# A change to a kernel

A Trainium2 kernel in raw Bass. Each change is traced through the code before it is run; then its result is given, and at the end why.

## The inputs

The reference program's inputs, by name, type and shape:

~~~text
L0_attn_inp: float32 [4, 2048, 512]
L0_attn_W_in: float32 [512, 2048]
L0_attn_conv_w: float32 [4, 1, 1024]
L0_attn_conv_b: float32 [1024]
L0_attn_W_x: float32 [1024, 32]
L0_attn_W_dt: float32 [1024, 1024]
L0_attn_b_dt: float32 [1024]
L0_attn_W_out: float32 [1024, 512]
L0_attn_A: float32 [1024, 16]
L0_attn_D: float32 [1024]
L0_ffn_W_r: float32 [512, 512]
L0_ffn_W_k: float32 [512, 512]
L0_ffn_W_v: float32 [512, 512]
L0_ffn_mu_r: float32 [512]
L0_ffn_mu_k: float32 [512]
~~~

## The kernel

This version passes the check below. Parts that the changes do not touch are left out, as marked.

~~~python
from contextlib import ExitStack
import concourse.bass as bass
from concourse import mybir
F32 = mybir.dt.float32
F32R = mybir.dt.float32r
ALU = mybir.AluOpType
ACT = mybir.ActivationFunctionType
P = 128
BATCH, SEQ, DM = 4, 2048, 512
DI, DS, KC = 1024, 16, 4
EPS = 1e-5
NB = DM // P
ND = DI // P
PAD_L, PAD_R = 1, 2
FT = 512
FJ = FT // P
FC = SEQ // FT
NX = FC
T = 256
TJ = T // P
# ... lines 21 to 33 stand in the diff
    mixer = hT_pad is not None
    x_v = x_in.rearrange("b (c j p) d -> (b c) p j d", c=FC, p=P)
    out_v = out.rearrange("b (c j p) d -> (b c) p j d", c=FC, p=P)
    with ExitStack() as ctx:
        def sb(n, shape, dt=F32):
            return ctx.enter_context(nc.sbuf_tensor(f"{name}_{n}", shape, dt))
        def sem(n):
            return ctx.enter_context(nc.semaphore(f"{name}_{n}"))
        ident = sb("ident", [P, P])
        w_hi = sb("w_hi", [P, 3, NB, DM], F32R)
        w_lo = sb("w_lo", [P, 3, NB, DM], F32R)
        mu = sb("mu", [P, 2, NB])
        half = sb("half", [P, FJ])
# ... lines 47 to 68 left out
        ps_kr = [ctx.enter_context(nc.psum_tensor(f"{name}_ps_kr{n}", [P, 512], F32)) for n in range(2)]
        ps_v = [ctx.enter_context(nc.psum_tensor(f"{name}_ps_v{n}", [P, 512], F32)) for n in range(FJ)]
        ps_t = [ctx.enter_context(nc.psum_tensor(f"{name}_ps_t{n}", [P, 512], F32)) for n in range(2)]
# ... lines 72 to 77 left out
        s_st = sem("ln_chain")
# ... lines 79 to 106 left out
        def over_chunks(eng, prologue, body):
            if prologue:
                prologue()
            with eng.Fori(0, BATCH - 1) as b:
                for c in range(FC):
                    body(b, c, FC * b + c, 0)
            for c in range(FC):
                body(BATCH - 1, c, FC * (BATCH - 1) + c, FC - c)
# ... lines 115 to 117 left out
        def _(sp):
            sp.dma_start(x[:, 0], x_v[0]).then_inc(s_x[0], 16)
            for n, w in enumerate((w_r, w_k, w_v)):
                sp.dma_start(w_nat[n], w.rearrange("(o p) c -> p o c", p=P)).then_inc(s_w, 16)
# ... lines 122 to 124 left out
            for c in range(1, NX):
                if c == NX - 1:
                    sp.wait_ge(s_wt, 3 * NB)
                sp.dma_start(x[:, c], x_v[c]).then_inc(s_x[c], 16)
            if mixer:
                sp.wait_ge(s_pad, 1)
                for b in range(BATCH):
                    sp.dma_start(hT_pad[:, :, b * ROW:b * ROW + PAD_L], zpad[:, :, 0:PAD_L],
                                 allow_slow_non_contiguous=True).then_inc(s_ht, 16)
                    sp.dma_start(hT_pad[:, :, (b + 1) * ROW - PAD_R:(b + 1) * ROW], zpad[:, :, 0:PAD_R]).then_inc(s_ht, 16)
                sp.dma_start(hT_pad[:, :, BATCH * ROW:], zpad[:, :, :]).then_inc(s_ht, 16)
            pads = (2 * BATCH + 1) * 16 if mixer else 0
            def body(b, c, i, left):
                sp.wait_ge(s_xs if mixer else s_x1, i + 1)
                sp.dma_start(out_v[i], x[:, c]).then_inc(s_out, 16)
                if left == 0:
                    sp.wait_ge(s_out, 16 * (i + 1))
                    sp.dma_start(x[:, c], x_v[i + NX]).then_inc(s_x[c], 16)
                if mixer:
                    sp.wait_ge(s_t2c, NB * (i + 1))
                    sp.dma_start(hT_pad[:, :, bass.ds(ROW * b + PAD_L + c * FT, FT)], h2T[:, :, 0:FT]).then_inc(s_ht, 16)
            over_chunks(sp, None, body)
            sp.wait_ge(s_out, 16 * BATCH * FC)
            if mixer:
                sp.wait_ge(s_ht, pads + 16 * BATCH * FC)
        @block.gpsimd
        def _(pool):
            nc.gpsimd.memset(ident[:, :], 0.0).then_inc(s_id, 1)
            nc.gpsimd.memset(half[:, :], -0.5).then_inc(s_id, 1)
# ... lines 154 to 158 left out
            def power(which, k):
                pool.wait_ge(s_ve, k + 1)
                nc.gpsimd.tensor_tensor(rstd[:, which], ve[:, which], half[:, :], ALU.pow).then_inc(s_rs, 1)
# ... lines 162 to 168 left out
            def prologue():
                power(0, 0)
                shift(0, 0)
                power(0, 1)
                shift(1, 1)
                power(0, 2)
            def body(b, c, i, left):
# ... lines 176 to 185 left out
        def _(act):
# ... lines 187 to 225 left out
            def prologue():
                act.wait_ge(s_id, 3)
                copy_xhT(0, 0, True)
                copy_weights()
                high_xk(0)
                high_xr(0)
                copy_k(0)
                copy_xhT(1, 1, False)
                high_xk(1)
                copy_r(0, range(FJ))
                high_xr(1)
            def body(b, c, i, left):
# ... lines 238 to 256 left out
        def _(dve):
            V = nc.vector
# ... lines 259 to 312 left out
            def body(b, c, i, left):
# ... lines 314 to 319 left out
                for j in range(FJ):
                    ins = V.scalar_tensor_tensor(out=x[:, c, j, :], in0=rt[:, j, :], scalar=0.25,
# ... lines 322 to 341 left out
        def _(pe):
            M = nc.tensor
            def turn_weights():
                for g in range(3 * NB):
# ... lines 346 to 349 left out
                    for o in range(NB):
                        ins = M.transpose(ps_t[g % 2][:, o * P:(o + 1) * P],
                                          w_nat[g // NB][:, o, (g % NB) * P:(g % NB + 1) * P], ident[:, :])
                    ins.then_inc(s_wt, 1)
            def turn(i, src, ready, done, copied_before):
                pe.wait_ge(ready, FJ * (i + 1))
                for f in range(NB):
                    copied_before(f)
                    for j in range(FJ):
                        ins = M.transpose(ps_t[f % 2][:, j * P:(j + 1) * P], src[:, j, f * P:(f + 1) * P], ident[:, :])
                    ins.then_inc(done, 1)
            def turn1(i):
                def bank(f):
                    if f >= 2:
                        pe.wait_ge(s_tc, NB * i + f - 1)
                    elif mixer and not (isinstance(i, int) and i < 3):
                        pe.wait_ge(s_t2c, NB * (i - 2))
                    elif not (isinstance(i, int) and i == 0):
                        pe.wait_ge(s_tc, NB * i)
                turn(i, hx, s_hx, s_t, bank)
            def turn2(i):
                def bank(f):
                    if f >= 2:
                        pe.wait_ge(s_t2c, NB * i + f - 1)
                    elif isinstance(i, int) and i >= BATCH * FC - 2:
                        pe.wait_ge(s_tc, NB * BATCH * FC)
                        if i == BATCH * FC - 1:
                            pe.wait_ge(s_t2c, NB * i)
                    else:
                        pe.wait_ge(s_tc, NB * (i + 3))
                turn(i, h2, s_h2, s_t2, bank)
            def bank_free(n, first):
                if not (first and n < 2):
                    pe.wait_ge(s_kre, n - 1)
            def split_product(ps, terms):
                last = len(terms) - 1
                for n, (a_hi, a_lo, b_hi, b_lo) in enumerate(terms):
                    M.matmul(ps, a_hi, b_lo, start=(n == 0), stop=False)
                    M.matmul(ps, a_hi, b_hi, start=False, stop=False)
                    ins = M.matmul(ps, a_lo, b_hi, start=False, stop=(n == last))
                return ins
            def k_products(i):
                pe.wait_ge(s_xk, i + 1)
                for d in range(NB):
                    bank_free(2 * NB * i + d, isinstance(i, int) and i == 0 and d < 2)
                    o = slice(d * P, (d + 1) * P)
                    ins = split_product(ps_kr[d % 2][:, :], [
                        (w_hi[:, 1, f, o], w_lo[:, 1, f, o], xk_hi[:, f, :], xk_lo[:, f, :]) for f in range(NB)])
                    ins.then_inc(s_kr, 1)
            def r_products(i):
                pe.wait_ge(s_xr, i + 1)
                for j in range(FJ):
                    bank_free(2 * NB * i + NB + j, False)
                    t = slice(j * P, (j + 1) * P)
                    ins = split_product(ps_kr[j % 2][:, :], [
                        (xr_hi[:, f, t], xr_lo[:, f, t], w_hi[:, 0, f, :], w_lo[:, 0, f, :]) for f in range(NB)])
                    ins.then_inc(s_kr, 1)
            def v_products(i, c):
# ... lines 408 to 412 left out
                for j in range(FJ):
                    t = slice(j * P, (j + 1) * P)
                    ins = split_product(ps_v[j][:, :], [
                        (ka_hi[:, d, t], ka_lo[:, d, t], w_hi[:, 2, d, :], w_lo[:, 2, d, :]) for d in range(NB)])
                    ins.then_inc(s_v, 1)
            def prologue():
                pe.wait_ge(s_id, 3)
                turn1(0)
                pe.wait_ge(s_w, 5 * 16)
                turn_weights()
                k_products(0)
                turn1(1)
                r_products(0)
            def body(b, c, i, left):
# ... lines 427 to 437 left out
def mixer_phase(nc, hT_pad, xs_in, w_in, conv_w, conv_b, w_x, w_dt, b_dt, w_out, a_mat, d_vec, bc_dram, out):
    xs_v = xs_in.rearrange("b (c j p) d -> (b c) p j d", c=MC, p=P)
    out_v = out.rearrange("b (c j p) d -> (b c) p j d", c=MC, p=P)
    LAST = BATCH * MC - 1
    with ExitStack() as ctx:
        def sb(n, shape):
            return ctx.enter_context(nc.sbuf_tensor(f"mx_{n}", shape, F32))
        def sem(n):
            return ctx.enter_context(nc.semaphore(f"mx_{n}"))
# ... lines 447 to 450 left out
        w_out_sb = sb("w_out", [P, ND, DM])
# ... lines 452 to 454 left out
        a_sb = sb("a", [P, ND, DS])
        d_sb = sb("d", [P, ND])
        hst = sb("hst", [P, ND, DS])
        hT = sb("hT", [P, 2, NB, TH])
        u = sb("u", [P, 2, ND, T])
        ct = sb("ct", [P, 2, T])
        en = sb("en", [P, 2, T])
# ... lines 462 to 477 stand in the diff
        s_wv = sem("vectors_loaded")
        s_wp = sem("weights_loaded")
        s_mean = sem("w_in_mean")
        s_cen = sem("w_in_centred")
        s_prep = sem("weights_scaled")
        s_ht = [sem(f"hT_loaded{n}") for n in range(2)]
        s_pi = sem("input_in_psum")
# ... lines 485 to 495 stand in the diff
        s_bl = [sem(f"b_loaded{n}") for n in range(NG)]
        s_cl = [sem(f"c_loaded{n}") for n in range(NG)]
        s_abs = sem("dt_abs")
        s_rl = sem("dt_relu")
        s_en = sem("dt_exp")
        s_sp = sem("dt_log")
        s_dl = sem("delta_ready")
        s_du = sem("du_ready")
# ... lines 504 to 513 stand in the diff
        s_g = sem("gated")
        s_x = sem("xs_loaded")
        s_o = sem("out_ready")
        s_out = sem("out_stored")
        s_rst = sem("state_zeroed")
# ... lines 519 to 559 stand in the diff
            if sequence:
                sequence(0)
            body(0, 0)
            body(1, 1)
            with eng.Fori(1, MC // 2) as c2:
                for par in range(2):
                    body(2 * c2 + par, par)
            with eng.Fori(1, BATCH) as b:
                if sequence:
                    sequence(b)
                with eng.Fori(0, MC // 2) as c2:
                    for par in range(2):
                        body(MC * b + 2 * c2 + par, par)
            if epilogue:
                epilogue()
        @block.sync
        def _(sp):
            def load_hT(b, c, par):
                sp.dma_start(hT[:, par], hT_pad[:, :, bass.ds(ROW * b + T * c, TH)]).then_inc(s_ht[par], 16)
            def spread(g, dst, done, first):
                rows = bc_dram[first + SG * g:first + SG * (g + 1), :].rearrange("s t -> (s t)")
                sp.dma_start(dst[:, g].rearrange("p s t -> p (s t)"),
                             rows.unsqueeze(0).to_broadcast([P, SG * T])).then_inc(done[g], 16)
            def store_bc(i):
                sp.wait_ge(s_bc, 16 * (i + 1))
                sp.dma_start(bc_dram[:, :], bc[:, :]).then_inc(s_bcd, 16)
                sp.wait_ge(s_bcd, 16 * (i + 1))
            def chunk(i, par, b_next, c_next):
                if not is0(i):
                    sp.wait_ge(s_out, 16 * i)
                sp.dma_start(xo[:, :, :], xs_v[i]).then_inc(s_x, 16)
                store_bc(i + 1)
# ... lines 592 to 603 stand in the diff
                sp.dma_start(w_in_sb[:, :, columns], w_in[:, columns].rearrange("(f p) n -> p f n", p=P)).then_inc(s_w[half], 16)
            for dst, src in (
                (cw[:, :, :], conv_w.rearrange("k o (f p) -> p (k o) f", p=P)),
                (cb[:, :], conv_b.rearrange("(f p) -> p f", p=P)),
                (bdt[:, :], b_dt.rearrange("(f p) -> p f", p=P)),
                (d_sb[:, :], d_vec.rearrange("(f p) -> p f", p=P)),
                (a_sb[:, :, :], a_mat.rearrange("(f p) n -> p f n", p=P)),
            ):
                sp.dma_start(dst, src, allow_slow_non_contiguous=True).then_inc(s_wv, 16)
            load_hT(0, 0, 0)
            for dst, src in ((w_x_sb, w_x), (w_dt_sb, w_dt), (w_out_sb, w_out)):
                sp.dma_start(dst[:, :, :], src.rearrange("(f p) n -> p f n", p=P)).then_inc(s_wp, 16)
# ... lines 616 to 625 left out
            with sp.Fori(1, MC // 2 - 1) as c2:
                for par in range(2):
                    chunk(2 * c2 + par, par, 0, 2 * c2 + 2 + par)
            last_pair(0)
            with sp.Fori(1, BATCH) as b:
                with sp.Fori(0, MC // 2 - 1) as c2:
                    for par in range(2):
                        chunk(MC * b + 2 * c2 + par, par, b, 2 * c2 + 2 + par)
                last_pair(b)
            sp.wait_ge(s_out, 16 * (LAST + 1))
        @block.gpsimd
        def _(pool):
            G = nc.gpsimd
            G.memset(ident[:, :], 0.0).then_inc(s_id, 1)
            G.memset(mean_w, 1.0 / DM).then_inc(s_id, 1)
# ... lines 641 to 651 stand in the diff
                    if g == 0:
                        pool.wait_ge(s_dl, ND * i + b + 1)
                        G.tensor_tensor(du[:, b % 2, :], dl[:, b % NL, :], u[:, par, b, :], ALU.mult).then_inc(s_du, 1)
                    if b == 0:
                        pool.wait_ge(s_bl[g], 16 * (i + 1))
                    if g == 0:
                        pool.wait_ge(s_du, ND * i + b + 1)
                    if not (is0(i) and n < NM):
# ... lines 660 to 669 stand in the diff
            def tap0(c, cp, b):
                act.wait_ge(s_pi, ND * c + b + 1)
                A.activation(u[:, cp, b, :], bank("in", b, c, cp)[:, 0:T], ACT.Identity, scale=cw[:, 0, b:b + 1],
                             bias=cb[:, b:b + 1]).then_inc(s_c0, 1)
            def conv_tanh(c, cp, b):
# ... lines 675 to 681 stand in the diff
                    act.wait_ge(s_bcd, 16 * c)
                A.activation(bc[:, :], bank("bc", 0, c, cp)[0:2 * DS, 0:T], ACT.Copy).then_inc(s_bc, 16)
            def relu(c, cp, b):
                ps = bank("dt", b, c, cp)[:, 0:T]
                act.wait_ge(s_pd, ND * c + b + 1)
                if b % 2 == 0 and not (is0(c) and b == 0):
                    act.wait_ge(s_dl, ND * c + b)
                A.activation(en[:, b % 2, :], ps, ACT.Abs, bias=bdt[:, b:b + 1]).then_inc(s_abs, 1)
                A.activation(dl[:, b % NL, :], ps, ACT.Relu, bias=bdt[:, b:b + 1]).then_inc(s_rl, 1)
            def exp_neg(c, b):
                act.wait_ge(s_abs, ND * c + b + 1)
                A.activation(en[:, b % 2, :], en[:, b % 2, :], ACT.Exp, scale=-1.0).then_inc(s_en, 1)
            def log(c, pair):
                act.wait_ge(s_en, ND * c + 2 * pair + 2)
                A.activation(en[:, :, :], en[:, :, :], ACT.Ln, bias=1.0).then_inc(s_sp, 1)
            def gate_tanh(c, cp, b):
                act.wait_ge(s_pz, ND * c + b + 1)
                if b >= 2 or not is0(c):
                    act.wait_ge(s_g, ND * c + b - 1)
# ... lines 701 to 713 stand in the diff
                    if AT["dt"][b] + RELU < 0:
                        relu(0, 0, b)
                    if AT["dt"][b] + EXP < 0:
                        exp_neg(0, b)
                    if b % 2 and LOG_AT[b // 2] < 0:
                        log(0, b // 2)
                A.preload_act_table_set("exp_and_others")
            def body(i, par):
                for n in range(NU):
                    b, g = divmod(n, NG)
# ... lines 724 to 758 stand in the diff
            V = nc.vector
            def weights():
                dve.wait_ge(s_wv, 16 * 5)
                V.tensor_scalar(cw[:, :, :], cw[:, :, :], 0.5, None, ALU.mult).then_inc(s_prep, 1)
                V.tensor_scalar(cb[:, :], cb[:, :], 0.5, None, ALU.mult).then_inc(s_prep, 1)
                for c in range(2 * DI // 512):
                    dve.wait_ge(s_mean, c + 1)
                    for f in range(NB):
                        w = w_in_sb[:, f, 512 * c:512 * (c + 1)]
                        ins = V.tensor_tensor(w, w, ps_m[c % 2][:, :], ALU.subtract)
                    ins.then_inc(s_cen, 1)
                dve.wait_ge(s_prep, 2)
            def conv(c, cp, b, step):
                q = u[:, cp, b, :]
                if step == 1:
                    dve.wait_ge(s_c0, ND * c + b + 1)
                else:
# ... lines 776 to 854 stand in the diff
                    for b, s in due(AT["in"], n, i, TAP):
# ... lines 856 to 864 stand in the diff
                    scans(i, n, 0)
                    for step in steps[1]:
                        step()
# ... lines 868 to 886 stand in the diff
            M = nc.tensor
            def evacuated(kind, b, c):
                if kind == "in":
                    pe.wait_ge(s_cq, ND * c + b + 1)
                elif kind == "bc":
# ... lines 892 to 902 stand in the diff
                    else:
# ... lines 904 to 915 stand in the diff
                    pe.wait_ge(s_ht[cp], 8 * (c - cp) + 16)
                ps = bank("in", b, c, cp)
                for f in range(NB):
                    ins = M.matmul(ps[:, 0:TH], w_in_sb[:, f, b * P:(b + 1) * P], hT[:, cp, f, :],
                                   start=(f == 0), stop=(f == NB - 1))
                ins.then_inc(s_pi, 1)
            def gate_product(c, cp, b):
                bank_free("gate", b, c)
                ps = bank("gate", b, c, cp)
                for f in range(NB):
                    ins = M.matmul(ps[:, 0:T], w_in_sb[:, f, DI + b * P:DI + (b + 1) * P], hT[:, cp, f, PAD_L:PAD_L + T],
                                   start=(f == 0), stop=(f == NB - 1))
                ins.then_inc(s_pz, 1)
            def bc_product(c, cp):
                bank_free("bc", 0, c)
                pe.wait_ge(s_u, ND * (c + 1))
                for k in range(ND):
                    ins = M.matmul(bank("bc", 0, c, cp)[0:2 * DS, 0:T], w_x_sb[:, k, :], u[:, cp, k, :],
                                   start=(k == 0), stop=(k == ND - 1))
                ins.then_inc(s_pb, 1)
            def dt_products(c, cp, b, ks):
                if ks[0] == 0:
                    bank_free("dt", b, c)
                    pe.wait_ge(s_u, ND * (c + 1))
                for k in ks:
                    ins = M.matmul(bank("dt", b, c, cp)[:, 0:T], w_dt_sb[:, k, b * P:(b + 1) * P],
# ... lines 942 to 967 stand in the diff
                pe.wait_ge(s_id, 3)
                for c in range(2 * DI // 512):
                    pe.wait_ge(s_w[512 * c // DI], 16)
                    if c >= 2:
                        pe.wait_ge(s_cen, c - 1)
                    for f in range(NB):
                        ins = M.matmul(ps_m[c % 2][:, :], mean_w, w_in_sb[:, f, 512 * c:512 * (c + 1)],
                                       start=(f == 0), stop=(f == NB - 1))
                    ins.then_inc(s_mean, 1)
                for kind, b in first_order:
                    if kind == "in":
                        input_product(0, 0, b)
                    elif kind == "bc":
                        pe.wait_ge(s_wp, 16 * 3)
                        bc_product(0, 0)
                    else:
                        dt_products(0, 0, b, range(ND))
# ... lines 985 to 992 stand in the diff
                    for b, s in due(AT["bc"], n, i):
                        bc_product(i + s, (par + s) % 2)
                    for b, s in due(AT["gate"], n, i):
                        gate_product(i + s, (par + s) % 2, b)
                    for b, s in due(AT["in"], n, i):
                        input_product(i + s, (par + s) % 2, b)
                    for b, s in due(AT["dt0"], n, i):
                        dt_products(i + s, (par + s) % 2, b, range(DT_EARLY))
                    if n >= SUM_LAG:
                        sum_states(i, n - SUM_LAG)
# ... lines 1003 to 1014 stand in the diff
    x2 = nc.dram_tensor("x2_scratch", (BATCH, SEQ, DM), F32).ap()
    hT_pad = nc.dram_tensor("hT_scratch", (P, NB, BATCH * ROW + TAIL), F32).ap()
    bc_dram = nc.dram_tensor("bc_scratch", (2 * DS, T), F32).ap()
# ... lines 1018 to 1023 left out
def kernel(**inputs):
# ... lines 1025 to 1029 left out
    for name in _INS:
        a = np.ascontiguousarray(inputs[name])
        arrays[f"in_{name}"] = a
        args.append(nc.dram_tensor(f"in_{name}", a.shape, mybir.dt.from_np(a.dtype), kind="ExternalInput").ap())
    args.append(nc.dram_tensor("out_dram", (BATCH, SEQ, DM), F32, kind="ExternalOutput").ap())
# ... lines 1035 to 1037 left out
~~~

## The check

Each version is built for the chip and then run in the instruction-level simulator with its race detector on. The run must end, and the outputs must be finite and agree with the reference within bounds. A version can fail by a data race, a semaphore race, a deadlock, NaN or inf, wrong values, a read of memory that it has not written, or a refusal by the build. The simulator fills memory that was never written with NaN and refuses most reads of bytes that still belong to an earlier tile. The race detector takes semaphore waits and drains, with what follows from them, as order. Queue order serves between TensorE's matmuls and transposes, except in the row-tile case below; on another engine it does not order a compute instruction's write after an earlier compute instruction's read, whatever the distance. It also counts as data races, when nothing orders them, two engines on one PSUM bank and 32-partition quadrant, reads included; two matmuls from different row tiles of one tiling mode into one bank and quadrant; and two Pool instructions in which different Q7 cores both read or both write the same 16 partitions, the cores being counted from each operand's start partition. A wait on an engine's compute instruction covers its earlier compute instructions. Most reads of SBUF or PSUM bytes last written under another tensor's name are refused, padding included.

## Change 1, to the kernel above

~~~diff
--- before.py
+++ after.py
@@ -21,13 +21,14 @@
 TH = T + PAD_L + PAD_R
 MC = SEQ // T
 SG = 4
+SD = 2
 NG = DS // SG
 NU = NG * ND
 NH = 8
 NM = 2
 NL = 4
-NA = 2
-NP = 4
+NA = 3
+NP = 3
 ROW = SEQ + PAD_L + PAD_R
 TAIL = T + TH
 def ffn_phase(nc, name, x_in, w_r, w_k, w_v, mu_r, mu_k, out, hT_pad=None):
@@ -462,16 +463,16 @@
         dl = sb("dl", [P, NL, T])
         du = sb("du", [P, 2, T])
         zs = sb("zs", [P, 2, T])
-        gy = sb("gy", [P, 2, T])
+        yd = sb("yd", [P, 2, T])
+        gy = sb("gy", [P, ND, T])
         bs = sb("bs", [P, NG, SG, T])
         cs = sb("cs", [P, NG, SG, T])
         bc = sb("bc", [2 * DS, T])
-        da = sb("da", [P, NA, SG, T])
         dbu = sb("dbu", [P, NM, SG, T])
         hp = sb("hp", [P, NH, SG, T])
         xo = sb("xo", [P, TJ, DM])
         ps_y = [ctx.enter_context(nc.psum_tensor(f"mx_ps_y{n}", [P, 512], F32)) for n in range(2)]
-        ps_o = [ctx.enter_context(nc.psum_tensor(f"mx_ps_o{n}", [P, DM], F32)) for n in range(TJ)]
+        ps_da = [ctx.enter_context(nc.psum_tensor(f"mx_ps_da{n}", [P, SD, T], F32)) for n in range(NA)]
         ps_m = [ctx.enter_context(nc.psum_tensor(f"mx_ps_m{n}", [P, 512], F32)) for n in range(NP)]
         s_id = sem("ident_made")
         s_w = [sem(f"w_in_loaded{n}") for n in range(2)]
@@ -485,11 +486,12 @@
         s_pz = sem("gate_in_psum")
         s_pb = sem("bc_in_psum")
         s_pd = sem("dt_in_psum")
-        s_po = sem("out_blocks_summed")
+        s_po = sem("out_steps_summed")
         s_c0 = sem("conv_tap0")
         s_cv = sem("conv_steps")
         s_cq = sem("conv_ready")
-        s_ct = sem("conv_tanh")
+        s_th = sem("conv_tanh")
+        s_ct = sem("conv_sigmoid")
         s_u = sem("u_ready")
         s_bc = sem("bc_copied")
         s_bcd = sem("bc_stored")
@@ -504,10 +506,11 @@
         s_m1 = sem("dbu_ready")
         s_da = sem("da_ready")
         s_sc = sem("scanned")
-        s_m2 = sem("hc_ready")
-        s_pr = sem("pairs_added")
+        s_kd = sem("psum_state_kept")
+        s_st = sem("sbuf_state_kept")
+        s_m2 = sem("psum_states_times_c")
+        s_pr = sem("sbuf_states_times_c")
         s_r = sem("states_summed")
-        s_st = sem("state_kept")
         s_zt = sem("z_tanh")
         s_zs = sem("zs_ready")
         s_yd = sem("yd_ready")
@@ -519,41 +522,44 @@
         block = ctx.enter_context(nc.Block())
         mean_w = hp[:, 0, 0, 0:P]
         AT = {
-            "in": [n - NU for n in (0, 2, 5, 7, 10, 12, 15, 17)],
-            "bc": [27 - NU],
+            "in": [n - NU for n in range(2, 2 * ND + 2, 2)],
+            "bc": [23 - NU],
             "dt": [NG * b - 2 * NG - 2 for b in range(ND)],
-            "gate": [NG * b + 1 for b in range(ND)],
+            "gate": [NG * b + 3 for b in range(ND)],
         }
         AT["dt0"] = [n - 1 for n in AT["dt"]]
         DT_EARLY = 4
         YG_AT = [NG * b + NG + 4 for b in range(ND)]
-        OUT_AT = [n + 2 for n in YG_AT]
-        EVAC_AT = [OUT_AT[-1] + 1]
-        TAP, TANH, SILU = 2, 3, 3
-        GATE, COPY = 2, 2
-        RELU, EXP, ADD = 2, 2, 0
-        LOG_AT = [AT["dt"][b] + 3 for b in range(1, ND, 2)]
-        PAIR_LAG, SUM_LAG = 3, 4
-        PAIRED = [n % NG != 0 for n in range(NU)]
+        AT["out"] = [YG_AT[-1] + 5 + 2 * j for j in range(TJ)]
+        EVAC_AT = [at + 2 for at in AT["out"]]
+        TAP, TANH, SILU = 1, 3, 4
+        GATE_TANH, GATE, COPY = 1, 2, 1
+        RELU, EXP, ADD, GATED = 1, 1, 1, 3
+        LOG_AT = [AT["dt"][b] + 2 for b in range(1, ND, 2)]
+        KEEP_LAG, PAIR_LAG, SUM_LAG = 2, 2, 4
+        DA_BANK = [p % NA for p in range(2 * NU - 1)] + [1]
+        def is0(i):
+            return isinstance(i, int) and i == 0
         def due(units, n, i, lag=0):
             shifts = (1, 0) if is0(i) else (1, 0, -1)
             return [(b, s) for s in shifts for b, at in enumerate(units) if at + lag == n - NU * s]
-        def is0(i):
-            return isinstance(i, int) and i == 0
+        def due_after(units, n, lag=0):
+            return [b for b, at in enumerate(units) if at + lag == NU + n]
         order = []
         for n in range(NU):
-            for kind, units in (("bc", "bc"), ("gate", "gate"), ("in", "in"), ("dt", "dt0")):
-                order += [(kind, b, s) for b, s in due(AT[units], n, 0)]
-        order.append(("skip", 0, 0))
+            for kind, units in (("out", "out"), ("bc", "bc"), ("gate", "gate"), ("in", "in"), ("dt", "dt0")):
+                order += [(kind, b, s) for b, s in due(AT[units], n, 1)]
         first_order = [(kind, b) for kind, units in (("in", "in"), ("bc", "bc"), ("dt", "dt0"))
                        for b, at in enumerate(AT[units]) if at < 0]
+        assert len(order) % NP == 0 and len(first_order) % NP == 0
         def shift(kind, b):
-            return 1 if AT["dt0" if kind == "dt" else kind][b] < 0 else 0
+            at = AT["dt0" if kind == "dt" else kind][b]
+            return 1 if at < 0 else -1 if at >= NU else 0
         def bank(kind, b, c, cp):
             s = shift(kind, b)
-            if is0(c) and s:
+            if is0(c) and s == 1:
                 return ps_m[first_order.index((kind, b)) % NP]
-            return ps_m[(len(first_order) + len(order) * ((cp - s) % 2) + order.index((kind, b, s))) % NP]
+            return ps_m[order.index((kind, b, s)) % NP]
         def over_chunks(eng, prologue, body, sequence=None, epilogue=None):
             if prologue:
                 prologue()
@@ -592,12 +598,14 @@
                 for g in range(NG):
                     sp.wait_ge(s_m1, NU * i + NU - NG + g + 1)
                     spread(g, bs, s_bl, 0)
+                for g in range(NG):
                     sp.wait_ge(s_m2, NU * i + NU - NG + g + 1)
+                    sp.wait_ge(s_pr, NU * i + NU - NG + g + 1)
                     spread(g, cs, s_cl, DS)
                     if g == 0:
                         sp.wait_ge(s_pz, ND * (i + 1))
                         load_hT(b_next, c_next, par)
-                sp.wait_ge(s_o, i + 1)
+                sp.wait_ge(s_o, TJ * (i + 1))
                 sp.dma_start(out_v[i], xo[:, :, :]).then_inc(s_out, 16)
             for half in range(2):
                 columns = slice(half * DI, (half + 1) * DI)
@@ -641,11 +649,33 @@
             pool.wait_ge(s_id, 2)
             G.affine_select(out=ident[:, :], in_=ident[:, :], compare_op=ALU.not_equal, fill=1.0,
                             base=0, pattern=[[-1, P]], channel_multiplier=1).then_inc(s_id, 1)
-            def pairs(c, n):
-                if PAIRED[n]:
-                    k = n % NH
-                    pool.wait_ge(s_m2, NU * c + n + 1)
-                    G.tensor_tensor(hp[:, k, 0:2, :], hp[:, k, 0:2, :], hp[:, k, 2:4, :], ALU.add).then_inc(s_pr, 1)
+            def silu(c, cp, b):
+                q = u[:, cp, b, :]
+                pool.wait_ge(s_ct, ND * c + b + 1)
+                G.tensor_tensor(q, ct[:, b % 2, :], q, ALU.mult).then_inc(s_u, 1)
+            def add_log(c, pair):
+                d = dl[:, 2 * pair % NL:2 * pair % NL + 2, :]
+                pool.wait_ge(s_sp, ND // 2 * c + pair + 1)
+                G.tensor_tensor(d, d, en[:, :, :], ALU.add).then_inc(s_dl, 2)
+            def gated(c, b):
+                pool.wait_ge(s_yd, ND * c + b + 1)
+                pool.wait_ge(s_zs, ND * c + b + 1)
+                if not is0(c):
+                    pool.wait_ge(s_po, TJ * c)
+                G.tensor_tensor(gy[:, b, :], yd[:, b % 2, :], zs[:, b % 2, :], ALU.mult).then_inc(s_g, 1)
+            def times_c(c, n):
+                b, g = divmod(n, NG)
+                if b == 0:
+                    pool.wait_ge(s_cl[g], 16 * (c + 1))
+                h = hp[:, n % NH, SD:SG, :]
+                pool.wait_ge(s_st, NU * c + n + 1)
+                G.tensor_tensor(h, h, cs[:, g, SD:SG, :], ALU.mult).then_inc(s_pr, 1)
+            def prologue():
+                for b in range(ND):
+                    silu(0, 0, b)
+                for pair, at in enumerate(LOG_AT):
+                    if at + ADD < 0:
+                        add_log(0, pair)
             def body(i, par):
                 for n in range(NU):
                     b, g = divmod(n, NG)
@@ -660,10 +690,22 @@
                         pool.wait_ge(s_sc, 2 * NU * i + 2 * (n - NM + 1))
                     G.tensor_tensor(dbu[:, n % NM], bs[:, g], bcast(du[:, b % 2, :], SG), ALU.mult).then_inc(s_m1, 1)
                     if n >= PAIR_LAG:
-                        pairs(i, n - PAIR_LAG)
+                        times_c(i, n - PAIR_LAG)
                     elif not is0(i):
-                        pairs(i - 1, NU + n - PAIR_LAG)
-            over_chunks(pool, None, body, None, lambda: [pairs(LAST, n) for n in range(NU - PAIR_LAG, NU)])
+                        times_c(i - 1, NU + n - PAIR_LAG)
+                    for bb, s in due(YG_AT, n, i, GATED):
+                        gated(i + s, bb)
+                    for bb, s in due(AT["in"], n, i, SILU):
+                        silu(i + s, (par + s) % 2, bb)
+                    for pair, s in due(LOG_AT, n, i, ADD):
+                        add_log(i + s, pair)
+            def epilogue():
+                for n in range(NG * 4):
+                    if n < PAIR_LAG:
+                        times_c(LAST, NU + n - PAIR_LAG)
+                    for bb in due_after(YG_AT, n, GATED):
+                        gated(LAST, bb)
+            over_chunks(pool, prologue, body, None, epilogue)
         @block.scalar
         def _(act):
             A = nc.scalar
@@ -675,7 +717,10 @@
                 act.wait_ge(s_cq, ND * c + b + 1)
                 if b >= 2 or not is0(c):
                     act.wait_ge(s_u, ND * c + b - 1)
-                A.activation(ct[:, b % 2, :], u[:, cp, b, :], ACT.Tanh).then_inc(s_ct, 1)
+                A.activation(ct[:, b % 2, :], u[:, cp, b, :], ACT.Tanh).then_inc(s_th, 1)
+            def conv_sigmoid(c, b):
+                act.wait_ge(s_th, ND * c + b + 1)
+                A.activation(ct[:, b % 2, :], ct[:, b % 2, :], ACT.Identity, bias=1.0).then_inc(s_ct, 1)
             def copy_bc(c, cp):
                 act.wait_ge(s_pb, c + 1)
                 if not is0(c):
@@ -701,13 +746,23 @@
                 A.activation(zs[:, b % 2, :], bank("gate", b, c, cp)[:, 0:T], ACT.Tanh, scale=0.5).then_inc(s_zt, 1)
             def keep(c, n):
                 b, g = divmod(n, NG)
-                A.activation(hst[:, b, SG * g:SG * (g + 1)], hp[:, n % NH, :, T - 1], ACT.Copy).then_inc(s_st, 1)
+                act.wait_ge(s_sc, 2 * (NU * c + n + 1))
+                A.activation(hst[:, b, SG * g + SD:SG * (g + 1)], hp[:, n % NH, SD:SG, T - 1], ACT.Copy).then_inc(s_st, 1)
+            def decay_bank_free(i, p):
+                before = max(q for q in range(p - 2 * NU, p) if DA_BANK[q % (2 * NU)] == DA_BANK[p])
+                if is0(i) and before < 0:
+                    return
+                if before % 2:
+                    act.wait_ge(s_sc, 2 * NU * i + before + 1)
+                else:
+                    act.wait_ge(s_m2, NU * i + before // 2 + 1)
             def prologue():
                 act.wait_ge(s_wv, 16 * 5)
                 act.wait_ge(s_prep, 2)
                 for b in range(ND):
                     tap0(0, 0, b)
                     conv_tanh(0, 0, b)
+                    conv_sigmoid(0, b)
                 copy_bc(0, 0)
                 A.preload_act_table_set("natural_log_exp_and_others")
                 for b in range(ND):
@@ -724,35 +779,42 @@
                     if g == 0:
                         act.wait_ge(s_dl, ND * i + b + 1)
                     for half in range(2):
-                        if half == 0 and not (is0(i) and n < NA):
-                            act.wait_ge(s_sc, 2 * NU * i + 2 * (n - NA + 1))
-                            keep(i if n >= NA else i - 1, (n - NA) % NU)
-                        for k in range(2):
-                            s = SG * g + 2 * half + k
-                            ins = A.activation(da[:, n % NA, s % SG, :], dl[:, b % NL, :], ACT.Exp, scale=a_sb[:, b, s:s + 1])
+                        p = 2 * n + half
+                        decay_bank_free(i, p)
+                        for k in range(SD):
+                            s = SG * g + SD * half + k
+                            ins = A.activation(ps_da[DA_BANK[p]][:, k, :], dl[:, b % NL, :], ACT.Exp, scale=a_sb[:, b, s:s + 1])
                         ins.then_inc(s_da, 1)
                         if half == 0:
+                            if n >= KEEP_LAG:
+                                keep(i, n - KEEP_LAG)
+                            elif not is0(i):
+                                keep(i - 1, NU + n - KEEP_LAG)
                             for bb, s in due(AT["in"], n, i, TAP):
                                 tap0(i + s, (par + s) % 2, bb)
                             for bb, s in due(AT["dt"], n, i, RELU):
                                 relu(i + s, (par + s) % 2, bb)
-                            for pair, s in due(LOG_AT, n, i):
-                                A.preload_act_table_set("natural_log_exp_and_others")
-                                log(i + s, pair)
+                            for bb, s in due(AT["in"], n, i, TANH):
+                                conv_tanh(i + s, (par + s) % 2, bb)
                     if due(LOG_AT, n, i):
+                        A.preload_act_table_set("natural_log_exp_and_others")
+                        for pair, s in due(LOG_AT, n, i):
+                            log(i + s, pair)
                         A.preload_act_table_set("exp_and_others")
-                    for bb, s in due(AT["gate"], n, i, GATE):
+                    for bb, s in due(AT["gate"], n, i, GATE_TANH):
                         gate_tanh(i + s, (par + s) % 2, bb)
                     for bb, s in due(AT["in"], n, i, TANH):
-                        conv_tanh(i + s, (par + s) % 2, bb)
+                        conv_sigmoid(i + s, bb)
                     for bb, s in due(AT["bc"], n, i, COPY):
                         copy_bc(i + s, (par + s) % 2)
                     for bb, s in due(AT["dt"], n, i, EXP):
                         exp_neg(i + s, bb)
             def epilogue():
-                for n in range(NU - NA, NU):
-                    act.wait_ge(s_sc, 2 * (NU * LAST + n + 1))
-                    keep(LAST, n)
+                for n in range(NG * 4):
+                    if n < KEEP_LAG:
+                        keep(LAST, NU + n - KEEP_LAG)
+                    for bb in due_after(AT["gate"], n, GATE_TANH):
+                        gate_tanh(LAST, LAST % 2, bb)
             over_chunks(act, prologue, body, None, epilogue)
         @block.vector
         def _(dve):
@@ -776,79 +838,62 @@
                     dve.wait_ge(s_cv, (KC - 2) * (ND * c + b) + step - 1)
                 V.scalar_tensor_tensor(out=q, in0=bank("in", b, c, cp)[:, step:step + T], scalar=cw[:, step, b:b + 1],
                                        in1=q, op0=ALU.mult, op1=ALU.add).then_inc(s_cq if step == KC - 1 else s_cv, 1)
-            def silu(c, cp, b):
-                dve.wait_ge(s_ct, ND * c + b + 1)
-                q = u[:, cp, b, :]
-                V.scalar_tensor_tensor(out=q, in0=ct[:, b % 2, :], scalar=1.0, in1=q,
-                                       op0=ALU.add, op1=ALU.mult).then_inc(s_u, 1)
-            def add_log(c, pair):
-                d = dl[:, 2 * pair % NL:2 * pair % NL + 2, :]
-                dve.wait_ge(s_sp, ND // 2 * c + pair + 1)
-                V.tensor_tensor(d, d, en[:, :, :], ALU.add).then_inc(s_dl, 2)
             def gate(c, cp, b):
                 dve.wait_ge(s_zt, ND * c + b + 1)
                 z = zs[:, b % 2, :]
                 V.scalar_tensor_tensor(out=z, in0=z, scalar=1.0, in1=bank("gate", b, c, cp)[:, 0:T],
                                        op0=ALU.add, op1=ALU.mult).then_inc(s_zs, 1)
-            def gated(c, cp, b):
-                y = gy[:, b % 2, :]
+            def with_skip(c, cp, b):
                 dve.wait_ge(s_r, NU * c + NG * (b + 1))
                 if b >= 2 or not is0(c):
-                    dve.wait_ge(s_po, ND * c + b - 1)
-                V.scalar_tensor_tensor(out=y, in0=u[:, cp, b, :], scalar=d_sb[:, b:b + 1],
+                    dve.wait_ge(s_g, ND * c + b - 1)
+                V.scalar_tensor_tensor(out=yd[:, b % 2, :], in0=u[:, cp, b, :], scalar=d_sb[:, b:b + 1],
                                        in1=ps_y[b % 2][:, 0:T], op0=ALU.mult, op1=ALU.add).then_inc(s_yd, 1)
-                dve.wait_ge(s_zs, ND * c + b + 1)
-                dve.wait_ge(s_yd, ND * c + b + 1)
-                V.tensor_tensor(y, y, zs[:, b % 2, :], ALU.mult).then_inc(s_g, 1)
-            def residual(c):
-                dve.wait_ge(s_po, ND * (c + 1))
+            def residual(c, j):
+                dve.wait_ge(s_po, TJ * c + j + 1)
                 dve.wait_ge(s_x, 16 * (c + 1))
-                for j in range(TJ):
-                    ins = V.tensor_tensor(xo[:, j, :], ps_o[j][:, :], xo[:, j, :], ALU.add)
-                ins.then_inc(s_o, 1)
-            def times_c(c, n):
+                V.tensor_tensor(xo[:, j, :], bank("out", j, c, 0)[:, :], xo[:, j, :], ALU.add).then_inc(s_o, 1)
+            def scans(i, n, half):
+                b, g = divmod(n, NG)
+                p = 2 * n + half
+                dve.wait_ge(s_da, 2 * NU * i + p + 1)
+                for k in range(SD):
+                    s = SD * half + k
+                    da = ps_da[DA_BANK[p]][:, k, :]
+                    ins = V.tensor_tensor_scan(da if half == 0 else hp[:, n % NH, s, :], da, dbu[:, n % NM, s, :],
+                                               hst[:, b, SG * g + s:SG * g + s + 1], ALU.mult, ALU.add)
+                ins.then_inc(s_sc, 1)
+            def keep(i, n):
+                b, g = divmod(n, NG)
+                dve.wait_ge(s_sc, 2 * (NU * i + n) + 1)
+                V.tensor_copy(hst[:, b, SG * g:SG * g + SD], ps_da[DA_BANK[2 * n]][:, :, T - 1]).then_inc(s_kd, 1)
+            def times_c(i, n):
                 b, g = divmod(n, NG)
                 if b == 0:
-                    dve.wait_ge(s_cl[g], 16 * (c + 1))
-                h = hp[:, n % NH]
-                dve.wait_ge(s_st, NU * c + n + 1)
-                V.tensor_tensor(h, h, cs[:, g], ALU.mult).then_inc(s_m2, 1)
-            def scans(i, n, half):
-                b, g = divmod(n, NG)
-                dve.wait_ge(s_da, 2 * (NU * i + n) + half + 1)
-                for k in range(2):
-                    s = 2 * half + k
-                    ins = V.tensor_tensor_scan(hp[:, n % NH, s, :], da[:, n % NA, s, :], dbu[:, n % NM, s, :],
-                                               hst[:, b, SG * g + s:SG * g + s + 1], ALU.mult, ALU.add)
-                ins.then_inc(s_sc, 1)
+                    dve.wait_ge(s_cl[g], 16 * (i + 1))
+                V.tensor_tensor(hp[:, n % NH, 0:SD, :], ps_da[DA_BANK[2 * n]][:, :, :], cs[:, g, 0:SD, :],
+                                ALU.mult).then_inc(s_m2, 1)
             def prologue():
                 weights()
                 for b in range(ND):
                     for step in range(1, KC):
                         conv(0, 0, b, step)
-                    silu(0, 0, b)
-                for pair, at in enumerate(LOG_AT):
-                    if at + ADD < 0:
-                        add_log(0, pair)
                 dve.wait_ge(s_wp, 16 * 3)
                 V.tensor_scalar(w_out_sb[:, :, :], w_out_sb[:, :, :], 0.5, None, ALU.mult).then_inc(s_prep, 1)
             seq = {}
             def sequence(b):
                 if not is0(b):
                     dve.wait_ge(s_st, NU * MC * b)
+                    dve.wait_ge(s_kd, NU * MC * b)
                 V.memset(hst[:, :, :], 0.0).then_inc(s_rst, 1)
                 seq["now"] = b
             def finish(i, par, n):
-                for b, s in due(AT["in"], n, i, SILU):
-                    silu(i + s, (par + s) % 2, b)
                 for b, s in due(AT["gate"], n, i, GATE):
                     gate(i + s, (par + s) % 2, b)
-                for pair, s in due(LOG_AT, n, i, ADD):
-                    add_log(i + s, pair)
                 for b, s in due(YG_AT, n, i):
-                    gated(i + s, (par + s) % 2, b)
-                for _, s in due(EVAC_AT, n, i):
-                    residual(i + s)
+                    with_skip(i + s, (par + s) % 2, b)
+                for j, s in due(EVAC_AT, n, i):
+                    residual(i + s, j)
             def body(i, par):
                 for n in range(NU):
                     steps = [[] for _ in range(KC)]
@@ -856,9 +901,10 @@
                         for step in range(1, KC):
                             steps[step].append(lambda b=b, s=s, step=step: conv(i + s, (par + s) % 2, b, step))
                     if n == 0:
-                        if not is0(i):
-                            dve.wait_ge(s_st, NU * i)
                         dve.wait_ge(s_rst, seq["now"] + 1)
+                    if not is0(i):
+                        dve.wait_ge(s_st, NU * (i - 1) + n + 1)
+                        dve.wait_ge(s_kd, NU * (i - 1) + n + 1)
                     dve.wait_ge(s_m1, NU * i + n + 1)
                     if not (is0(i) and n < NH):
                         dve.wait_ge(s_r, NU * i + n - NH + 1)
@@ -868,19 +914,19 @@
                     scans(i, n, 1)
                     for step in steps[2]:
                         step()
-                    if n > 0:
-                        times_c(i, n - 1)
-                    elif not is0(i):
-                        times_c(i - 1, NU - 1)
+                    keep(i, n)
+                    times_c(i, n)
                     for step in steps[3]:
                         step()
                     finish(i, par, n)
             def epilogue():
-                times_c(LAST, NU - 1)
-                for b, at in enumerate(YG_AT):
-                    if at >= NU:
-                        gated(LAST, LAST % 2, b)
-                residual(LAST)
+                for n in range(NG * 4):
+                    for b in due_after(AT["gate"], n, GATE):
+                        gate(LAST, LAST % 2, b)
+                    for b in due_after(YG_AT, n):
+                        with_skip(LAST, LAST % 2, b)
+                    for j in due_after(EVAC_AT, n):
+                        residual(LAST, j)
             over_chunks(dve, prologue, body, sequence, epilogue)
         @block.tensor
         def _(pe):
@@ -892,11 +938,13 @@
                     pe.wait_ge(s_bc, 16 * (c + 1))
                 elif kind == "dt":
                     pe.wait_ge(s_rl, ND * c + b + 1)
+                elif kind == "gate":
+                    pe.wait_ge(s_zs, ND * c + b + 1)
                 else:
-                    pe.wait_ge(s_zs, ND * c + b + 1)
+                    pe.wait_ge(s_o, TJ * c + b + 1)
             def bank_free(kind, b, c):
                 s = shift(kind, b)
-                if is0(c) and s:
+                if is0(c) and s == 1:
                     at = first_order.index((kind, b)) - NP
                     if at >= 0:
                         evacuated(*first_order[at], 0)
@@ -904,12 +952,15 @@
                         pe.wait_ge(s_cen, 2 * DI // 512)
                     return
                 i, at = c - s, order.index((kind, b, s)) - NP
-                if at < 0 and is0(i):
+                while is0(i) and at >= 0 and order[at][2] == -1:
+                    at -= NP
+                if is0(i) and at < 0:
                     evacuated(*first_order[at], 0)
                     return
-                if order[at][0] == "skip":
-                    at -= NP
-                evacuated(order[at][0], order[at][1], i + order[at][2] - (1 if at < 0 else 0))
+                if at >= 0:
+                    evacuated(order[at][0], order[at][1], i + order[at][2])
+                elif not (isinstance(i, int) and i == 1 and order[at][2] == -1):
+                    evacuated(order[at][0], order[at][1], i - 1 + order[at][2])
             def input_product(c, cp, b):
                 bank_free("in", b, c)
                 if b == 0:
@@ -942,26 +993,22 @@
                                    u[:, cp, k, :], start=(k == 0), stop=(k == ND - 1), skip_group_check=True)
                 if ks[-1] == ND - 1:
                     ins.then_inc(s_pd, 1)
-            def out_product(c, b):
-                pe.wait_ge(s_g, ND * c + b + 1)
-                if b == 0 and not is0(c):
-                    pe.wait_ge(s_o, c)
-                for j in range(TJ):
-                    ins = M.matmul(ps_o[j][:, :], gy[:, b % 2, j * P:(j + 1) * P], w_out_sb[:, b, :],
-                                   start=(b == 0), stop=(b == ND - 1), skip_group_check=True)
+            def out_product(c, j):
+                bank_free("out", j, c)
+                pe.wait_ge(s_g, ND * (c + 1))
+                for b in range(ND):
+                    ins = M.matmul(bank("out", j, c, 0)[:, :], gy[:, b, j * P:(j + 1) * P], w_out_sb[:, b, :],
+                                   start=(b == 0), stop=(b == ND - 1))
                 ins.then_inc(s_po, 1)
             def sum_states(c, n):
                 b, g = divmod(n, NG)
                 if g == 0 and (b >= 2 or not is0(c)):
                     pe.wait_ge(s_yd, ND * c + b - 1)
-                if PAIRED[n]:
-                    pe.wait_ge(s_pr, sum(PAIRED) * c + sum(PAIRED[:n + 1]))
-                else:
-                    pe.wait_ge(s_m2, NU * c + n + 1)
-                states = SG // 2 if PAIRED[n] else SG
-                for k in range(states):
+                pe.wait_ge(s_m2, NU * c + n + 1)
+                pe.wait_ge(s_pr, NU * c + n + 1)
+                for k in range(SG):
                     ins = M.matmul(ps_y[b % 2][:, 0:T], ident[:, :], hp[:, n % NH, k, :],
-                                   start=(g == 0 and k == 0), stop=(g == NG - 1 and k == states - 1),
+                                   start=(g == 0 and k == 0), stop=(g == NG - 1 and k == SG - 1),
                                    skip_group_check=True)
                 ins.then_inc(s_r, 1)
             def prologue():
@@ -985,8 +1032,8 @@
                 pe.wait_ge(s_prep, 3)
             def body(i, par):
                 for n in range(NU):
-                    for b, s in due(OUT_AT, n, i):
-                        out_product(i + s, b)
+                    for j, s in due(AT["out"], n, i):
+                        out_product(i + s, j)
                     for b, s in due(AT["dt"], n, i):
                         if not (is0(i + s) and shift("dt", b)):
                             dt_products(i + s, (par + s) % 2, b, range(DT_EARLY, ND))
@@ -1003,12 +1050,11 @@
                     elif not is0(i):
                         sum_states(i - 1, NU + n - SUM_LAG)
             def epilogue():
-                for n in range(NU, NU + NG + SUM_LAG + 2):
-                    for b, at in enumerate(OUT_AT):
-                        if at == n:
-                            out_product(LAST, b)
-                    if n - SUM_LAG < NU:
-                        sum_states(LAST, n - SUM_LAG)
+                for n in range(NG * 4):
+                    for j in due_after(AT["out"], n):
+                        out_product(LAST, j)
+                    if n < SUM_LAG:
+                        sum_states(LAST, NU + n - SUM_LAG)
             over_chunks(pe, prologue, body, None, epilogue)
 def program(nc, inp, w_in, conv_w, conv_b, w_x, w_dt, b_dt, w_out, a_mat, d_vec, w_r, w_k, w_v, mu_r, mu_k, out):
     xs = nc.dram_tensor("xs_scratch", (BATCH, SEQ, DM), F32).ap()
~~~

### Trace

1. Hunks in order.
 - Constants: SD=2, NA 2→3, NP 4→3.
 - Buffers: gy grows to ND slots, yd is new, and `da` moves from SBUF to three PSUM tiles `ps_da`. ps_o goes, and out products move to `ps_m` through `bank("out", ...)`.
 - Semaphores: s_th, s_kd added; s_ct, s_m2, s_pr, s_st, s_po redefined.
 - Schedule tables: AT, lags, DA_BANK, due_after, order, shift, bank.
 - SP: cs spread also waits s_pr; s_o counts TJ per chunk.
 - Pool takes silu, add_log, gated and half of times_c. ACT takes conv_sigmoid, keep of states 2–3 and decay_bank_free.
 - DVE: scans of states 0–1 in place in PSUM, keep, half of times_c, with_skip, residual per j.
 - PE: evacuated, bank_free, out_product, sum_states, epilogue.

2. Space. PSUM: ps_y 2 + ps_da 3 + ps_m 3 = 8 banks. A ps_da tile is 2·256·4 = 2048 bytes, one bank exactly. SBUF per partition: gy +6 KiB, yd +2 KiB, da −8 KiB, so the net is zero.

3. Operands. The scan reads `da` from PSUM, dbu and hst from SBUF; times_c reads one PSUM input, as do gate, with_skip and residual. The Trainium skill's PSUM page allows VectorE at most one PSUM tensor input and 4-byte writes, so these are legal. Every operand of the work Pool takes over (ct, u, dl, en, yd, zs, gy, hp, cs) is in SBUF.

4. Are decay banks reused too early? DA_BANK is p%3 for p=0..62, then 1 at p=63. At p=0, before is −4 (bank 0), even, so the wait is s_m2 ≥ 32i−1: times_c of unit 30. At p=1, before is −1, giving s_sc ≥ 64i; at p=2, s_m2 ≥ 32i. At p=63, before is 61, giving s_sc ≥ 64i+62. Mid chunk, p=20 waits on p=17's scans and p=21 on times_c of unit 9. Each wait names the last reader of that bank, so no PSUM collision arises here.

5. DVE to DVE order: `keep` waits `s_sc` ≥ 2(32i+n)+1, exactly the half-0 scans, and times_c follows that wait. The write of hp waits s_r of unit n−8. The next chunk's scans wait s_st and s_kd for the same unit one chunk back. State carry is ordered.

6. Pool times_c multiplies hp[2:4] in place after `s_st` ≥ NU·c+n+1, which ACT's keep raises after its own s_sc wait. PE's sum waits both s_m2 and s_pr. The cs refill waits both too: cs[3] needs unit 31's Pool product at trip 1 of the next chunk, while the first use of cs[3] is trip 3. No cycle.

7. Could u, ct, dl or zs be overwritten while in use? tap0 of b=7 runs at n=17 and refills the parity of two chunks back. Its last reader, with_skip b=7, ran at DVE n=4, and ACT's wait for p=34 (on p=31) covers that. ct: tanh waits s_u of b−2. zs: tanh waits s_g of b−2. dl: relu(4) at n=7 waits s_dl ≥ 8c+4, a Pool instruction at n=5 that follows du(0) at n=0. These close.

8. The ps_m order. By trip n, indices: dt3 0, in0 1, gate0 2, in1 3, dt4 4, in2 5, gate1 6, in3 7, out0 8, dt5 9, in4 10, out1 11, gate2 12, in5 13, dt6 14, in6 15, gate3 16, in7 17, dt7 18, gate4 19, dt0 20, bc 21, gate5 22, dt1 23, gate6 24, dt2 25, gate7 26. That is 27 entries, and first_order has 8+1+3 = 12; both divide by 3. Each unit waits on the entry three places earlier.

9. Steady trips. out0 (n=9) waits in2 of the next chunk: its conv ran at n=7. dt5 (n=9) waits gate1, evacuated by DVE at n=9. out1 (n=11) waits out0's residual at DVE n=11. dt6 (n=13) waits out1's residual at DVE n=13. From PE, DVE at those trips needs only earlier work, so the steady loop advances.

10. First trips. In chunk 0 no out product runs, and dt6 at index 14 looks back: 11 and 8 are shift −1, so `at -= NP` reaches 5, in2. Correct. In chunk 1, out0 of c=0 gives i=1 and waits on in2 of c=2, which chunk 1 issues at n=6. Correct.

11. Last trips. The PE epilogue, at n=9, calls `out_product(LAST, j)` with LAST = 4·8−1 = 31. Then `bank_free("out", 0, 31)`: `shift` returns −1 because 41 ≥ 32, so `i, at = c - s, ...` gives i=32 and at=8−3=5. order[5] is ("in", 2, 1). `if at >= 0:` leads to `evacuated(order[at][0], order[at][1], i + order[at][2])`, i.e. evacuated("in", 2, 33), which is `pe.wait_ge(s_cq, ND * c + b + 1)` = 8·33+3 = 267.

12. How far does s_cq go? Only conv with step KC−1 raises it, by one. The DVE prologue does 8 for c=0. Each body does `due(AT["in"], n, i, TAP)`: all "in" times are −30..−16, so only s=1 matches, giving 8 for c=i+1. Bodies i=0..31 give 256. The total is 264, for c=0..32. The DVE epilogue has gate, with_skip and residual but no conv. 267 is never reached.

13. Does anything bypass the wait? `while is0(i)` is false for i=32, the `i == 1` exemption is in the other branch, and out_product calls bank_free unconditionally. In a hypothetical chunk 32, in2 for c=33 would have been issued at n=6; the epilogue issues no input product. PE stops there, s_po stays at 62, and `residual(LAST, 0)` waits for s_po ≥ 63. SP then waits in vain for s_o ≥ 64 and the last out store is never issued.

14. Remaining places: the other epilogues match lags (gate_tanh n=0, gate n=1, with_skip n=0 and 4, gated n=3 and 7, keep n=0 and 1). Pool finishes; DVE and SP depend on PE. The left-out last_pair lines add no conv.

15. Weighing: no race was found in the reused banks or buffers. The s_cq wait is certain on every schedule, since it follows from counts alone. The forecast is a hang at the end of the mixer phase, PE waiting for 267 on a semaphore that ends at 264.

Verdict before the run: it deadlocks (chance of passing: 4 in 100).

### Result

The version deadlocked.

~~~text
DeadlockException: Deadlock detected!
simulate(): machine quiescent with 5 timeline(s) still parked — deadlock:
  The program has branches, so an instruction said to be still to come may never run.
  Core 0: PE is stuck at I-17682 (EventSemaphore, just before kernel.py:1000): mx_conv_ready (Sem154) is 264 and must be >= 267. Everything found on this core that adds to it has run; DVE I-14402 (TensorScalarPtr, kernel.py:839) is the last in program order.
  Core 0: DVE is stuck at I-14755 (EventSemaphore, just before kernel.py:855): mx_out_steps_summed (Sem151) is 62 and must be >= 63. PE I-17690 (Matmult, kernel.py:1000) would add 1, but comes 8 instructions after I-17682, where PE is stuck; 1 more instruction would add to it.
  Core 0: PL is stuck at I-17715 (EventSemaphore, just before kernel.py:153): barrier_Pool_Activation_PE_DVE_SP_gather (Sem96) is 1 and must be >= 4. SP I-17712 (Drain, just before kernel.py:120) would add 1, but comes 4 instructions after I-4220, where SP is stuck; 6 more instructions would add to it.
  Core 0: ACT is stuck at I-17707 (EventSemaphore, just before kernel.py:196): barrier_Pool_Activation_PE_DVE_SP_release (Sem97) is 0 and must be >= 1. PL I-17716 (EventSemaphore, just before kernel.py:153) would add 4, but comes 1 instruction after I-17715, where PL is stuck; 1 more instruction would add to it.
  Core 0: SP is stuck at I-4220 (DMACopy, kernel.py:609): mx_out_ready (Sem187) is 62 and must be >= 64. DVE I-14756 (TensorTensor, kernel.py:855) would add 1, but comes 1 instruction after I-14755, where DVE is stuck; 1 more instruction would add to it.
~~~

## Trying a fix

Steps 11 to 13 found this: PE's wait on mx_conv_ready for 267, at 264, is `bank_free` naming in2 of chunk 33, never issued; DVE's 62 against 63 and SP's 62 against 64 follow. A repair can step past units of missing chunks to the bank's last real one.

~~~diff
--- before.py
+++ after.py
@@ -955,4 +955,6 @@
                 while is0(i) and at >= 0 and order[at][2] == -1:
                     at -= NP
+                while isinstance(i, int) and i == LAST + 1 and at >= 0 and order[at][2] >= 0:
+                    at -= NP
                 if is0(i) and at < 0:
                     evacuated(*first_order[at], 0)
~~~

For out0 of chunk 31, index 5 steps to 2 and to -1, which is gate7 of chunk 31: `s_zs` must reach 256, and DVE's epilogue supplies that at n=1. Out1 keeps index 8, out0's residual, `s_o` at 63. Bank residue stays 2, and no wait or storage is added elsewhere. Nothing in the epilogues then waits in a ring. The risk left is a race that the hang hid, or a fault in the phase after the mixer. Chance of passing: 88 in 100.

The patched version passed the check.

The run confirms that the hang is gone and that no race or fault in a later phase was hidden behind it; the patched version was not run on a chip. The patch cures the fault: out0 of chunk 31 now waits for gate7, the real last user of its bank, and out1's wait is unchanged. It adds no surplus order and gives up no part of the change.

## Why change 1 failed

The rule comes from the code's counts: a wait above a semaphore's final total never ends. A bank wait must therefore name a unit that some trip really issues, and of the units that use `ps_m` only the spilled out products are issued past the last chunk. A chip would hang too; the Trainium skill's page on debugging hangs lists unsatisfiable semaphore waits as a cause.

In the kernel before the change, out products wrote their own `ps_o` and called no `bank_free`, so no bank wait looked into a trip after the last.

The trace in hindsight. The verdict before the run was right. Steps 11 and 12 decided it, and they hold, as does step 13 on what DVE and SP then wait for. The recounted `order` (27 entries), `first_order` (12), DA_BANK waits and epilogue lags agree with the code. Step 14 touched the left-out `last_pair` lines; the message settles this with "Everything found on this core that adds to it has run". No second fault was named, and the run of the patched version showed none.

To carry over. When a software-pipelined kernel derives bank waits from a cyclic schedule and work spills into an epilogue, evaluate the wait for the last chunk with numbers and compare its target with the semaphore's final total, since the virtual next trip issues only the spilled entries.
